# A change to a kernel

A Trainium2 kernel in raw Bass. Each change is traced through the code before it is run; then its result is given, and at the end why.

## The reference

~~~python
import numpy as np
import jax
import jax.numpy as jnp
def _softmax(x, axis=-1):
    return jax.nn.softmax(x, axis=axis)
def _gelu(x):
    return jax.nn.gelu(x, approximate=True)
def _silu(x):
    return jax.nn.silu(x)
def _sigmoid(x):
    return jax.nn.sigmoid(x)
def _layernorm(x, axis=-1, eps=1e-05):
    m = jnp.mean(x, axis=axis, keepdims=True)
    v = jnp.var(x, axis=axis, keepdims=True)
    return (x - m) / jnp.sqrt(v + eps)
def _scatter_add(tgt, idx, src, axis=0):
    return tgt.at[idx].add(src)
def _segment_sum(src, seg, n):
    return jax.ops.segment_sum(src, seg, n)
kernel_name = 'mk_seq_postln_d1_jaxref_r4_b8af93'
def setup_inputs(seed: int=0):
    np.random.seed(seed)
    _w = jnp.asarray
    def _L0_attn_setup():
        import jax, jax.numpy as jnp
        import numpy as np
        OFFSETS = sorted(set(range(0, 33)) | {48, 64, 96, 128, 192, 64, 96, 128, 192, 256, 384})
        B, N, D, H = (2, 512, 256, 16)
        HD = D // H
        def _shift(t, delta, n):
            if delta == 0:
                return t
            if delta >= n:
                return jnp.zeros_like(t)
            return jnp.pad(t[:, :, :n - delta], ((0, 0), (0, 0), (delta, 0), (0, 0)))
        key = jax.random.key(seed)
        ks = jax.random.split(key, 4)
        x = jax.random.normal(ks[0], (B, N, D), jnp.float32)
        Wqkv = jax.random.normal(ks[1], (D, 3 * D), jnp.float32) * D ** (-0.5)
        bqkv = jnp.zeros((3 * D,), jnp.float32)
        Wout = jax.random.normal(ks[2], (D, D), jnp.float32) * D ** (-0.5)
        bout = jnp.zeros((D,), jnp.float32)
        Wgate = jax.random.normal(ks[3], (D, D), jnp.float32) * D ** (-0.5)
        bgate = jnp.full((D,), 2.0, jnp.float32)
        alphas = np.linspace(0.2, 2.0, H, dtype=np.float32)
        deltas = np.log1p(np.asarray(OFFSETS, dtype=np.float32))
        pos_bias = jnp.asarray(-deltas[:, None] * alphas[None, :], jnp.float32)
        return dict(x=x, Wqkv=Wqkv, bqkv=bqkv, Wout=Wout, bout=bout, Wgate=Wgate, bgate=bgate, pos_bias=pos_bias)
    _L0_attn_in = _L0_attn_setup()
    def _L0_ffn_setup():
        import jax, jax.numpy as jnp
        import numpy as np
        B, T, C, E, K, CAP, H = (8, 512, 256, 8, 2, 1024, 1024)
        key = jax.random.key(seed)
        ks = jax.random.split(key, 6)
        s = 0.02
        return {'x': jax.random.normal(ks[0], (B, T, C), jnp.float32), 'rw1': s * jax.random.normal(ks[1], (C, H), jnp.float32), 'rb1': jnp.zeros((H,), jnp.float32), 'rw2': s * jax.random.normal(ks[2], (H, E), jnp.float32), 'rb2': jnp.zeros((E,), jnp.float32), 'ew1': s * jax.random.normal(ks[3], (E, C, H), jnp.float32), 'eb1': jnp.zeros((E, H), jnp.float32), 'ew2': s * jax.random.normal(ks[4], (E, H, C), jnp.float32), 'eb2': jnp.zeros((E, C), jnp.float32)}
    _L0_ffn_in = _L0_ffn_setup()
    _d = {'L0_attn_x': _L0_attn_in['x'], 'L0_attn_Wqkv': _L0_attn_in['Wqkv'], 'L0_attn_bqkv': _L0_attn_in['bqkv'], 'L0_attn_Wout': _L0_attn_in['Wout'], 'L0_attn_bout': _L0_attn_in['bout'], 'L0_attn_Wgate': _L0_attn_in['Wgate'], 'L0_attn_bgate': _L0_attn_in['bgate'], 'L0_attn_pos_bias': _L0_attn_in['pos_bias'], 'L0_ffn_rw1': _L0_ffn_in['rw1'], 'L0_ffn_rb1': _L0_ffn_in['rb1'], 'L0_ffn_rw2': _L0_ffn_in['rw2'], 'L0_ffn_rb2': _L0_ffn_in['rb2'], 'L0_ffn_ew1': _L0_ffn_in['ew1'], 'L0_ffn_eb1': _L0_ffn_in['eb1'], 'L0_ffn_ew2': _L0_ffn_in['ew2'], 'L0_ffn_eb2': _L0_ffn_in['eb2']}
    _x0 = _d['L0_attn_x']
    _d['L0_attn_x'] = jax.random.normal(jax.random.fold_in(jax.random.key(seed), 1), (16, 512, 256), dtype=_x0.dtype)
    del _x0
    return _d
def reference(L0_attn_x, L0_attn_Wqkv, L0_attn_bqkv, L0_attn_Wout, L0_attn_bout, L0_attn_Wgate, L0_attn_bgate, L0_attn_pos_bias, L0_ffn_rw1, L0_ffn_rb1, L0_ffn_rw2, L0_ffn_rb2, L0_ffn_ew1, L0_ffn_eb1, L0_ffn_ew2, L0_ffn_eb2):
    def _L0_attn_ref(x, Wqkv, bqkv, Wout, bout, Wgate, bgate, pos_bias):
        import jax, jax.numpy as jnp
        import numpy as np
        OFFSETS = sorted(set(range(0, 33)) | {48, 64, 96, 128, 192, 64, 96, 128, 192, 256, 384})
        B, N, D, H = (2, 512, 256, 16)
        HD = D // H
        def _shift(t, delta, n):
            if delta == 0:
                return t
            if delta >= n:
                return jnp.zeros_like(t)
            return jnp.pad(t[:, :, :n - delta], ((0, 0), (0, 0), (delta, 0), (0, 0)))
        b, n, d = x.shape
        scale = HD ** (-0.5)
        qkv = x @ Wqkv + bqkv
        q, k, v = jnp.split(qkv, 3, axis=-1)
        q = q.reshape(b, n, H, HD).transpose(0, 2, 1, 3)
        k = k.reshape(b, n, H, HD).transpose(0, 2, 1, 3)
        v = v.reshape(b, n, H, HD).transpose(0, 2, 1, 3)
        scores = jnp.stack([jnp.einsum('bhnd,bhnd->bhn', q, _shift(k, delta, n)) for delta in OFFSETS], axis=-1) * scale
        scores = scores + pos_bias.T[None, :, None, :]
        invalid = jnp.arange(n)[:, None] < jnp.asarray(OFFSETS)[None, :]
        scores = jnp.where(invalid[None, None], -jnp.inf, scores)
        alpha = jax.nn.softmax(scores, axis=-1)
        out = jnp.zeros_like(q)
        for i, delta in enumerate(OFFSETS):
            out = out + alpha[..., i:i + 1] * _shift(v, delta, n)
        flat = out.transpose(0, 2, 1, 3).reshape(b, n, d)
        gate = jax.nn.sigmoid(x @ Wgate + bgate)
        return flat * gate @ Wout + bout
    def _L0_ffn_ref(x, rw1, rb1, rw2, rb2, ew1, eb1, ew2, eb2):
        import jax, jax.numpy as jnp
        import numpy as np
        B, T, C, E, K, CAP, H = (8, 512, 256, 8, 2, 1024, 1024)
        Bx, Tx, Cx = x.shape
        N = Bx * Tx
        logits = jax.nn.relu(x @ rw1 + rb1) @ rw2 + rb2
        vals, ids = jax.lax.top_k(logits, K)
        probs = jax.nn.softmax(vals, axis=-1)
        ids_f = ids.reshape(N * K)
        probs_f = probs.reshape(N * K)
        xr = jnp.repeat(x.reshape(N, Cx), K, axis=0)
        m = jax.nn.one_hot(ids_f, E, dtype=jnp.int32)
        pos = jnp.cumsum(m, axis=0) - 1
        pos_tok = jnp.take_along_axis(pos, ids_f[:, None], axis=1)[:, 0]
        keep = (pos_tok < CAP).astype(x.dtype)
        pos_c = jnp.clip(pos_tok, 0, CAP - 1)
        disp = jnp.zeros((E, CAP, Cx), x.dtype).at[ids_f, pos_c].add(xr * keep[:, None])
        h = jax.nn.relu(jnp.einsum('enc,ech->enh', disp, ew1) + eb1[:, None, :])
        eo = jnp.einsum('enh,ehc->enc', h, ew2) + eb2[:, None, :]
        y = eo[ids_f, pos_c] * (probs_f * keep)[:, None]
        return y.reshape(Bx, Tx, K, Cx).sum(axis=2)
    x = L0_attn_x
    x = _layernorm(x + _L0_attn_ref(x, L0_attn_Wqkv, L0_attn_bqkv, L0_attn_Wout, L0_attn_bout, L0_attn_Wgate, L0_attn_bgate, L0_attn_pos_bias), axis=-1)
    x = _layernorm(x + _L0_ffn_ref(x, L0_ffn_rw1, L0_ffn_rb1, L0_ffn_rw2, L0_ffn_rb2, L0_ffn_ew1, L0_ffn_eb1, L0_ffn_ew2, L0_ffn_eb2), axis=-1)
    return x
_drawn_inputs = setup_inputs
def setup_inputs(seed=0):
    import zlib
    import numpy as np
    out = dict(_drawn_inputs(seed))
    spreads = {'L0_attn_bqkv': (0.0, 0.1),
     'L0_attn_bout': (0.0, 0.1),
     'L0_attn_bgate': (2.0, 0.6),
     'L0_ffn_rb1': (0.0, 0.1),
     'L0_ffn_rb2': (0.0, 0.1),
     'L0_ffn_eb1': (0.0, 0.422),
     'L0_ffn_eb2': (0.0, 0.1)}
    factors = {}
    for name, (base, spread) in spreads.items():
        noise = np.random.default_rng([zlib.crc32(name.encode()), seed]).standard_normal(out[name].shape)
        drawn = base * np.exp(spread * noise) if base else spread * noise
        out[name] = jnp.asarray(drawn.astype(out[name].dtype))
    for name, factor in factors.items():
        out[name] = (out[name] * factor).astype(out[name].dtype)
    return out
~~~

## The kernel

This version passes the check below. Parts that the changes do not touch are left out, as marked.

~~~python
import concourse.bass as bass
from concourse import mybir
from contextlib import ExitStack
FP32 = mybir.dt.float32
F16 = mybir.dt.float16
U32 = mybir.dt.uint32
I32 = mybir.dt.int32
ALU = mybir.AluOpType
ACT = mybir.ActivationFunctionType
AX = mybir.AxisListType
P = 128
B, N, D, H = 16, 512, 256, 16
HD = D // H
TILES = N // P
# ... lines 15 to 18 left out
FAR_STEP = 16
E, CAP, FF = 8, 1024, 1024
# ... lines 21 to 26 stand in the diff
NEG16 = -30000.0
DROPPED = 65536.0
PAIRS = H // 2
STACK = 64
MROW = 3 * HD
KST = MROW + 1
# ... lines 33 to 36 left out
CLEARINGS = 8
# ... lines 38 to 57 left out
POOL_HEADS = (0, 2, 3, 5, 9, 11, 13, 14)
# ... lines 59 to 61 left out
class Apart:
    def __init__(self, eng, passed):
        self.eng, self.passed = eng, passed
    def wait_ge(self, sem, value):
        self.eng.wait_ge(sem, value)
        if not isinstance(value, int):
            self.eng.sem_inc(self.passed, 1)
class Batch:
    def __init__(self, i, c, width=2):
        self.i, self.c, self.width = i, c, width
    def at(self, k, plus=0):
        v = k * self.c + plus
        return v if self.i is None else self.i * (self.width * k) + v
    def half(self, k, plus=0):
        v = k * (self.c // self.width) + plus
        return v if self.i is None else self.i * k + v
    @property
    def par(self):
        return self.c % self.width
    def shift(self, d):
        return Batch(self.i, self.c + d, self.width)
    def in_range(self):
        return self.i is not None or 0 <= self.c < B
def wait(eng, sem, value):
    if not isinstance(value, int) or value > 0:
        eng.wait_ge(sem, value)
# ... lines 88 to 108 left out
    bank, before = GP[FIRST_LOOP, stage, part, k]
    it = n.shift(-AHEAD[stage])
    return bank, it.at(GP_PER, before - FIRST_LOOP * GP_PER)
def run_iterations(eng, name, head, part, tail=None):
# ... lines 113 to 129 left out
    with eng.Fori(FIRST_LOOP // 2, (LAST_LOOP + 1) // 2) as i:
        one(Batch(i, 0))
        one(Batch(i, 1))
    for c in range(LAST_LOOP + 1, B + 2):
        one(Batch(None, c))
# ... lines 135 to 140 stand in the diff
    out_rows = out.rearrange("b n d -> (b n) d")
    def dram(name, shape, dt):
        return nc.dram_tensor(name, shape, dt, kind="Internal").ap()
    bias_vec = dram("bias_vec", (H, P, P + N), FP32)
    near_vec = dram("near_vec", (H, 32, 96), F16)
# ... lines 146 to 161 stand in the diff
def attention(nc, g):
    ctx = ExitStack()
    with ctx:
        def sb(name, shape, dt):
            return ctx.enter_context(nc.sbuf_tensor(name, shape, dt))
        def pb(name, shape, dt):
# ... lines 168 to 174 stand in the diff
        pos_bias = g["pos_bias"]
        score_bias = sb("score_bias", [P, 2, PAIRS, N], FP32)
# ... lines 177 to 186 left out
        wr2 = sb("wr2", [P, HT, 2 * E], F16)
        bqk = sb("bqk", [P, 4], FP32)
        bvg = sb("bvg", [P, 2 * D], FP32)
# ... lines 190 to 198 stand in the diff
        rows32 = sb("rows32", [P, 4, N], FP32)
        qk16 = sb("qk16", [P, 2, 4, N], F16)
        qs = [sb(f"qs{i}", [P, PAIRS, N], F16) for i in range(2)]
        ks = [sb(f"ks{i}", [P, PAIRS, N], F16) for i in range(2)]
# ... lines 203 to 216 left out
        stats = sb("stats", [P, TILES, 6], FP32)
        mv = sb("mv", [P, TILES, 2], FP32)
        veps = sb("veps", [P, TILES], FP32)
# ... lines 220 to 226 stand in the diff
        top = sb("top", [P, TILES, 8], FP32)
        topi = sb("topi", [P, TILES, 8], U32)
        topf = sb("topf", [P, TILES, 2], FP32)
        onehot = sb("onehot", [P, TILES, 2, E], FP32)
        chosen = sb("chosen", [P, TILES, E], F16)
        rpos = sb("rpos", [P, TILES, E], FP32)
        rover = sb("rover", [P, TILES, E], FP32)
# ... lines 234 to 240 stand in the diff
        gp = [pb(f"gp{i}", [P, 512], FP32) for i in range(GP_BANKS)]
        st = [pb(f"st{i}", [P, 512], FP32) for i in range(ST_BANKS)]
        opv = pb("opv", [P, 2, TILES, VW], FP32)
        setup(nc, g, locals())
        sp_passed, dve_passed, pool_passed = sem("sp_passed"), sem("dve_passed"), sem("pool_passed")
# ... lines 246 to 262 left out
        rstd_ready, y_ready = sem("rstd_ready"), sem("y_ready")
        yh_ready, yl_ready, y_stored = sem("yh_ready"), sem("yl_ready"), sem("y_stored")
        hid_lo = sem("hid_lo")
# ... lines 266 to 272 stand in the diff
            return gp[bank]
        def drained(eng, n, stage, part, k):
            bank, before = gp_slot(n, stage, part, k)
            eng.wait_ge(gp_drained[bank], before + 1)
# ... lines 277 to 286 left out
        def split_done(eng, n, h):
            mine = [g for g in range(H) if (g in POOL_HEADS) == (h in POOL_HEADS)]
# ... lines 289 to 296 left out
        block = ctx.enter_context(nc.Block())
        @block.sync
        def _(sync):
            sp = Apart(sync, sp_passed)
            def load_x(n):
                wait(sp, xh_ready, n.at(1))
                wait(sp, xl_ready, n.at(1))
                sync.dma_start(xin[:, :, :], g["x_rows"][bass.ds(n.at(N), N), :].rearrange("(t p) d -> p t d", p=P)).then_inc(x_loaded, 16)
            def head(n, h):
                if not n.in_range():
                    return
# ... lines 308 to 314 stand in the diff
                    if n.i is not None or n.c > 0:
                        drained(sp, n.shift(-1), "outp", "w", 1)
                    sync.dma_start(xres[:, :, :], g["x_rows"][bass.ds(n.at(N), N), :].rearrange("(t p) d -> p t d", p=P)).then_inc(xres_loaded, 16)
            def proj(n, part):
# ... lines 319 to 321 left out
                sp.wait_ge(qk_split, n.at(4, 2 * w + 2))
                if w == 0:
                    wait(sp, stack_in[n.par], n.half(192))
# ... lines 325 to 355 left out
            def load_tables():
                for e in range(2):
                    for half in range(2):
                        r = STACK * e + 32 * half
                        sync.dma_start(near_mask[r:r + 32, :, :], window(near_vec, e, 31, 32, 64)).then_inc(tables_in, 16)
                    for gg in range(2):
                        sync.dma_start(far_mask[STACK * e:STACK * e + 32, gg, :, :], window(far_vec, e, 31, 32, 32)).then_inc(tables_in, 16)
# ... lines 363 to 372 stand in the diff
                bank, before = gp_slot(n, stage, part, k)
                wait(pe, gp_drained[bank], before)
# ... lines 375 to 387 left out
            def scores(n, h):
                p, e = h // 2, h % 2
                rows = slice(STACK * e, STACK * e + KST)
# ... lines 391 to 438 left out
            def maxp(n, part):
# ... lines 440 to 453 left out
                for e in (range(2) if part[:4] == "near" else (int(part[3]) % 2,)):
# ... lines 455 to 457 left out
                    if part[:4] == "near":
                        i = int(part[4])
                        rows = slice(r0, r0 + (2 if i == 0 else 1) * 32)
# ... lines 461 to 542 left out
            def weights(n, h):
                bank, before = st_slot(n, h, 2)
                act.wait_ge(st_drained[bank], before + 1)
                wait(act, pv_done, n.at(H, h - 1))
                nc.scalar.activation(p16[:, h % 2, 0, :], sc[:, h % 2, :], ACT.Exp)
                nc.scalar.activation(sc[:, h % 2, :], sc[:, h % 2, :], ACT.Exp).then_inc(exp_ready, 1)
            def tail(it, k):
                if head_at(it, k):
                    weights(*head_at(it, k))
                if k % 2 == 1 and head_at(it, k - 2):
                    evacuate_values(*head_at(it, k - 2))
# ... lines 554 to 623 left out
        def _(dve):
# ... lines 625 to 717 left out
            def rank(n, part):
                RS = 12
                def step(k, instruction):
                    instruction.then_inc(r_step, 1)
                    (alone if k == 2 else dve).wait_ge(r_step, n.at(RS, k))
# ... lines 723 to 739 left out
                elif part == "c":
# ... lines 741 to 746 left out
                    nc.vector.reciprocal(rprob[:, :, 0], rdiff[:, :]).then_inc(w_step, 1)
                    dve.wait_ge(r_step, n.at(RS, 6))
                    nc.vector.tensor_scalar(rover[:, :, :], rpos[:, :, :], float(CAP), DROPPED, ALU.is_ge, ALU.mult).then_inc(r_step, 1)
                    gp_done(nc.vector.tensor_tensor(taken[:, :], bank[:, E * TILES:E * (TILES + 1)], taken[:, :], ALU.add), n, "rank", "c", 0)
                    dve.wait_ge(w_step, n.at(2, 2))
                    nc.vector.tensor_tensor(rprob[:, :, 1], rexp[:, :], rprob[:, :, 0], ALU.mult).then_inc(rprob_ready, 1)
                    dve.wait_ge(r_step, n.at(RS, 7))
                    step(8, nc.vector.tensor_tensor(rpos[:, :, :], rpos[:, :, :], rover[:, :, :], ALU.add))
                    step(9, nc.vector.tensor_tensor(rpos[:, :, :], rpos[:, :, :], expert_row[:, :, :], ALU.add))
# ... lines 756 to 769 stand in the diff
                last = nc.vector.memset(near_mask[STACK * e + 32:STACK * e + 64, :, 0:32], NEG16)
            last.then_inc(mask_ready, 1)
            run_iterations(dve, "dve", head, dict(proj=proj, maxp=maxp, gate0=gate, gate=gate, outp=outp, rout=rout, rank=rank))
        @block.gpsimd
        def _(gpsimd):
# ... lines 775 to 800 left out
            def rank(n, part):
                if part[0] == "s":
                    if part == "s0":
                        if n.i is None and n.c == 0:
                            pool.wait_ge(cleared, 16 * CLEARINGS)
                        pool.wait_ge(sidx_ready, n.at(1, 1))
                        pool.wait_ge(yh_ready, n.at(1, 1))
                        pool.wait_ge(yl_ready, n.at(1, 1))
                    t = int(part[1])
                    for k in range(2):
                        nc.gpsimd.indirect_dma_start(
                            out=disp[:, :], out_offset=bass.IndirectOffsetOnAxis(ap=sidx[:, t, k:k + 1], axis=0),
                            in_=y16[:, t, :], in_offset=None, bounds_check=SLOTS - 1, oob_is_err=False).then_inc(scattered, 16)
            def gate(n, part):
                if part == "mul":
                    pool.wait_ge(og_hi, n.at(1, 1))
                    nc.gpsimd.tensor_tensor(og16[:, 1, :, :].rearrange("q t d -> q (t d)"), og[:, :, :].rearrange("q a d -> q (a d)"),
                                            og16[:, 0, :, :].rearrange("q t d -> q (t d)"), ALU.subtract).then_inc(og_lo, 1)
# ... lines 819 to 823 left out
            pool.wait_ge(scattered, 128 * B)
def setup(nc, g, a):
    with ExitStack() as ctx:
        def sem(name):
            return ctx.enter_context(nc.semaphore(name))
        ident, zero_rows = g["ident"], a["y16"]
        bias_vec, near_vec, far_vec, disp, pos_bias = g["bias_vec"], g["near_vec"], g["far_vec"], g["disp"], g["pos_bias"]
# ... lines 831 to 847 left out
        loaded, stored = sem("setup_loaded"), sem("setup_stored")
        hi, lo = sem("setup_hi"), sem("setup_lo")
        base, vec_base, vec_done, biased = sem("setup_base"), sem("vec_base"), sem("vec_done"), sem("setup_biased")
# ... lines 851 to 858 left out
        with nc.Block() as block:
            @block.sync
            def _(sp):
                for dst, src in loads:
                    sp.dma_start(dst, src, allow_slow_non_contiguous=True).then_inc(loaded, 16)
                sp.wait_ge(vec_done, 1)
                for vec, copies, src in ((bias_vec, P, vec_b), (near_vec, 32, vec_n), (far_vec, 32, vec_f)):
                    sp.dma_start(vec, src.unsqueeze(1).to_broadcast([H, copies, vec.shape[2]])).then_inc(stored, 16)
                sp.wait_ge(stored, 48)
            @block.gpsimd
            def _(pool):
# ... lines 870 to 879 left out
                nc.gpsimd.affine_select(out=ident[:, :], in_=ident[:, :], compare_op=ALU.not_equal, fill=1.0,
                                        base=0, pattern=[[-1, P]], channel_multiplier=1)
                nc.gpsimd.affine_select(out=a["before_mat"][:, :], in_=a["before_mat"][:, :], compare_op=ALU.is_gt, fill=0.0,
                                        base=0, pattern=[[1, P]], channel_multiplier=-1).then_inc(base, 1)
                count += 1
                pool.wait_ge(base, count)
                for e in range(2):
                    r = STACK * e
                    for t, rows, c0, blocks in ((a["sel_rest"], slice(r, r + 32), 0, 4), (a["sel_first"], slice(r, r + 32), 32, 3),
                                                (a["sel_first"], slice(r + 32, r + 64), 0, 1)):
                        v = t[rows, c0:c0 + 32 * blocks].rearrange("r (b q) -> r b q", q=32)
                        nc.gpsimd.affine_select(out=v, in_=v, compare_op=ALU.not_equal, fill=1.0, base=0,
                                                pattern=[[0, blocks], [-1, 32]], channel_multiplier=1).then_inc(base, 1)
# ... lines 893 to 901 stand in the diff
                act.wait_ge(loaded, 16 * len(loads))
                for src, h, _ in splits:
                    nc.scalar.activation(h, src, ACT.Copy, scale=WS).then_inc(hi, 1)
                nc.scalar.mul(a["bqk"][:, 0:2], a["bqk"][:, 0:2], HD ** -0.5)
            @block.vector
            def _(dve):
# ... lines 908 to 928 left out
def experts(nc, g):
    ROWS = 512
    GROUPS = CAP // ROWS
    RT = ROWS // P
    with ExitStack() as ctx:
        def sb(name, shape, dt):
# ... lines 935 to 955 stand in the diff
        tr_full = [sem(f"tr_full{i}") for i in range(2)]
        tr_drained = [sem(f"tr_drained{i}") for i in range(2)]
# ... lines 958 to 964 stand in the diff
                step(Batch(None, c), 1)
            with eng.Fori(1, E // 2 - 1) as i:
                for c in range(2):
                    step(Batch(i, c), 0)
                    step(Batch(i, c), 1)
            for c in range(E - 2, E):
                step(Batch(None, c), 0)
                step(Batch(None, c), 1)
        def nxt(e, gr):
            return (e, 1) if gr == 0 else (e.shift(1), 0)
        def prev(e, gr):
            return (e, 0) if gr == 1 else (e.shift(-1), 1)
        def exists(e):
            return e.i is not None or 0 <= e.c < E
        with nc.Block() as block:
            @block.sync
            def _(sp):
                def load_w1(e):
                    wait(sp, w1_lo, e.at(1))
                    sp.dma_start(w1s[:, :, :], g["ew1"].rearrange("e (c p) n -> p (e c) n", p=P)[:, bass.ds(e.at(CT), CT), :]).then_inc(w1_in, 16)
                def load_w2(e):
                    wait(sp, w2_lo, e.at(1))
# ... lines 987 to 996 stand in the diff
                load_w2(Batch(None, 0))
                load_rows(Batch(None, 0), 1)
                sp.dma_start(b2[:, :, :].rearrange("p e d -> p (e d)"), g["eb2"].rearrange("e d -> (e d)").partition_broadcast(P)).then_inc(b2_in, 16)
                def step(e, gr):
# ... lines 1001 to 1012 stand in the diff
                    pe.wait_ge(rows_in[gr], e.at(16, 16))
                    for i in range(2):
                        wait(pe, tr_drained[i], e.at(2, gr))
# ... lines 1016 to 1049 left out
                def step(e, gr):
                    up_product(e, gr)
                    if exists(nxt(e, gr)[0]):
                        transposes(*nxt(e, gr))
                    if exists(prev(e, gr)[0]):
                        down_product(*prev(e, gr))
# ... lines 1056 to 1062 left out
            def _(act):
                alone = Apart(act, act_passed)
# ... lines 1065 to 1076 left out
                def step(e, gr):
                    wait(alone, dn_full, e.at(4, 2 * gr - 2))
                    for h in range(HT):
                        alone.wait_ge(up_full, e.at(16, 8 * gr + h + 1))
                        wait(alone, h_lo, e.at(16, 8 * gr + h - 1))
                        nc.scalar.activation(h16[:, gr, 0, h, :], up[h % 4][:, :], ACT.Relu, bias=g_b1(e, h), scale=1.0 / WS)
                        nc.scalar.activation(h32[:, h % 2, :], up[h % 4][:, :], ACT.Relu, bias=g_b1(e, h), scale=1.0 / WS).then_inc(up_drained, 1)
                    if exists(nxt(e, gr)[0]):
                        row_evacuation(act, nc.scalar.copy, 1, *nxt(e, gr))
                    if exists(e.shift(1)):
                        (split_w1 if gr == 0 else split_w2)(e.shift(1))
# ... lines 1088 to 1091 left out
            def _(dve):
                def split_w1(e):
                    dve.wait_ge(w1_hi, e.at(1, 1))
                    nc.vector.scalar_tensor_tensor(w1[e.par][:, 1, :, :], w1s[:, :, :], WS, w1[e.par][:, 0, :, :], ALU.mult, ALU.subtract).then_inc(w1_lo, 1)
# ... lines 1096 to 1112 stand in the diff
                    if exists(nxt(e, gr)[0]):
                        row_evacuation(dve, nc.vector.tensor_copy, 0, *nxt(e, gr))
                    if exists(e.shift(1)):
                        (split_w1 if gr == 0 else split_w2)(e.shift(1))
                    if exists(prev(e, gr)[0]):
                        down_evacuation(*prev(e, gr))
                run(dve, step)
                down_evacuation(Batch(None, E - 1), 1)
def combine(nc, g):
    BUFS = 4
    with ExitStack() as ctx:
        def sb(name, shape, dt):
# ... lines 1125 to 1226 stand in the diff
def kernel(**inputs):
    import numpy as _np
# ... lines 1229 to 1241 left out
~~~

## The check

Each version is built for the chip and then run in the instruction-level simulator with its race detector on. The run must end, and the outputs must be finite and agree with the reference within bounds. A version can fail by a data race, a semaphore race, a deadlock, NaN or inf, wrong values, a read of memory that it has not written, or a refusal by the build. The simulator fills memory that was never written with NaN and refuses most reads of bytes that still belong to an earlier tile. The race detector takes semaphore waits and drains, with what follows from them, as order. Queue order serves between TensorE's matmuls and transposes, except in the row-tile case below; on another engine it does not order a compute instruction's write after an earlier compute instruction's read, whatever the distance. It also counts as data races, when nothing orders them, two engines on one PSUM bank and 32-partition quadrant, reads included; two matmuls from different row tiles of one tiling mode into one bank and quadrant; and two Pool instructions in which different Q7 cores both read or both write the same 16 partitions, the cores being counted from each operand's start partition. A wait on an engine's compute instruction covers its earlier compute instructions. Most reads of SBUF or PSUM bytes last written under another tensor's name are refused, padding included.

## Change 1, to the kernel above

~~~diff
--- before.py
+++ after.py
@@ -21,6 +21,9 @@
 HT = FF // P
 TOK = B * N
 SLOTS = E * CAP
+TAIL = 8
+ROW = 2 * D + TAIL
+SPARE = N
 LN_EPS = 1e-5
 WS = 64.0
 NEG = -1e30
@@ -135,6 +138,8 @@
 def head_at(it, k):
     n = it.shift(k // H)
     return (n, k % H) if n.in_range() else None
+def tail(rows, dt):
+    return rows[:, :, 2 * D:ROW].bitcast(dt)
 def build(nc, x, Wqkv, bqkv, Wout, bout, Wgate, bgate, pos_bias,
           rw1, rb1, rw2, rb2, ew1, eb1, ew2, eb2, out):
     x_rows = x.rearrange("b n d -> (b n) d")
@@ -146,16 +151,14 @@
     far_vec = dram("far_vec", (H, 32, 64), F16)
     qk_dram = [dram(f"qk_dram{i}", (4, D, N), F16) for i in range(2)]
     m_dram = [dram(f"m_dram{i}", (H, N), F16) for i in range(2)]
-    xln = dram("xln", (TOK, D), FP32)
-    disp = dram("disp", (SLOTS, 2 * D), F16)
-    eo = dram("eo", (SLOTS, D), FP32)
+    xln = dram("xln", (TOK + SPARE, D), FP32)
+    disp = dram("disp", (SLOTS, ROW), F16)
     outer = ExitStack()
     with outer:
         def keep(name, shape, dt):
             return outer.enter_context(nc.sbuf_tensor(name, shape, dt))
         ident = keep("ident", [P, P], F16)
-        gslot = keep("gslot", [P, TOK // P * 2], U32)
-        gweight = keep("gweight", [P, TOK // P * 2], FP32)
+        expert_id = keep("expert_id", [P, E], FP32)
         attention(nc, locals())
         experts(nc, locals())
         combine(nc, locals())
@@ -168,7 +171,7 @@
             return ctx.enter_context(nc.psum_tensor(name, shape, dt))
         def sem(name):
             return ctx.enter_context(nc.semaphore(name))
-        ident, gslot, gweight = g["ident"], g["gslot"], g["gweight"]
+        ident, expert_id = g["ident"], g["expert_id"]
         xln, disp, qk_dram = g["xln"], g["disp"], g["qk_dram"]
         m_dram = g["m_dram"]
         bias_vec, near_vec, far_vec = g["bias_vec"], g["near_vec"], g["far_vec"]
@@ -190,9 +193,9 @@
         bo = sb("bo", [P, D], FP32)
         br1 = sb("br1", [P, HT], FP32)
         br2 = sb("br2", [P, TILES, E], FP32)
-        expert_id = sb("expert_id", [P, E], FP32)
         expert_row = sb("expert_row", [P, TILES, E], FP32)
         taken = sb("taken", [P, E], FP32)
+        token_id = sb("token_id", [P, TILES], FP32)
         xin = sb("xin", [P, TILES, D], FP32)
         x16 = sb("x16", [P, 2, TILES, D], F16)
         featT = sb("featT", [P, 2, CT, N], F16)
@@ -220,7 +223,7 @@
         halfneg = sb("halfneg", [P, TILES], FP32)
         rstd = sb("rstd", [P, TILES], FP32)
         nmr = sb("nmr", [P, TILES], FP32)
-        y16 = sb("y16", [P, TILES, 2 * D], F16)
+        y16 = sb("y16", [P, TILES, ROW], F16)
         hid16 = sb("hid16", [P, 2, HT, N], F16)
         oden = sb("oden", [P, TILES * H, HD], FP32)
         lg = sb("lg", [P, TILES, E], FP32)
@@ -234,7 +237,6 @@
         rprod = sb("rprod", [P, TILES, 2, E], FP32)
         rslot = sb("rslot", [P, TILES, 2], FP32)
         sidx = sb("sidx", [P, TILES, 2], U32)
-        rkeep = sb("rkeep", [P, TILES, 2], FP32)
         rdiff = sb("rdiff", [P, TILES], FP32)
         rexp = sb("rexp", [P, TILES], FP32)
         rprob = sb("rprob", [P, TILES, 2], FP32)
@@ -266,7 +268,7 @@
         r_step, w_step, chosen_ready = sem("r_step"), sem("w_step"), sem("chosen_ready")
         diff_ready, rexp_ready, sidx_ready = sem("diff_ready"), sem("rexp_ready"), sem("sidx_ready")
         scattered, cleared = sem("scattered"), sem("cleared")
-        tables_in, mask_ready = sem("tables_in"), sem("mask_ready")
+        tables_in, mask_ready, spare_in = sem("tables_in"), sem("mask_ready"), sem("spare_in")
         def full(eng, n, stage, part, k):
             bank, before = gp_slot(n, stage, part, k)
             eng.wait_ge(gp_full[bank], before + 1)
@@ -308,7 +310,7 @@
                 if n.i is None and n.c == 0 and 1 <= h <= CLEARINGS:
                     rows = slice((h - 1) * SLOTS // CLEARINGS, h * SLOTS // CLEARINGS)
                     sync.dma_start(disp[rows, :].rearrange("(b p t) d -> p b (t d)", p=P, t=TILES),
-                                   y16[:, :, :].rearrange("p t d -> p (t d)").unsqueeze(1).to_broadcast([P, SLOTS // CLEARINGS // P // TILES, 2 * TILES * D])).then_inc(cleared, 16)
+                                   y16[:, :, :].rearrange("p t d -> p (t d)").unsqueeze(1).to_broadcast([P, SLOTS // CLEARINGS // P // TILES, TILES * ROW])).then_inc(cleared, 16)
                 if h == 0 and n.shift(2).in_range() and not (n.i is None and n.c + 2 >= B):
                     load_x(n.shift(2))
                 if h == 9:
@@ -363,10 +365,12 @@
                 for e in range(2):
                     sync.dma_start(score_bias[:, e, :, :], window(bias_vec, e, P - 1, P, N)).then_inc(tables_in, 16)
             load_x(Batch(None, 0))
+            sync.dma_start(xln[TOK:TOK + SPARE, :], g["x_rows"][0:SPARE, :]).then_inc(spare_in, 16)
             load_tables()
             load_x(Batch(None, 1))
             run_iterations(sync, "sp", head, dict(proj=proj, maxp=maxp, outp=outp))
             sp.wait_ge(y_stored, 16 * B)
+            sp.wait_ge(spare_in, 16)
         @block.tensor
         def _(pe):
             def unit(n, stage, part, k):
@@ -756,14 +760,12 @@
                     step(10, nc.vector.tensor_tensor(rprod[:, :, :, :], onehot[:, :, :, :], rpos[:, :, :].unsqueeze(2).to_broadcast([P, TILES, 2, E]), ALU.mult))
                     step(11, nc.vector.tensor_reduce(rslot[:, :, :], rprod[:, :, :, :], AX.X, ALU.add))
                     wait(dve, scattered, n.at(128))
-                    nc.vector.tensor_copy(sidx[:, :, :], rslot[:, :, :]).then_inc(sidx_ready, 1)
-                    nc.vector.tensor_scalar(gslot[:, bass.ds(n.at(2 * TILES), 2 * TILES)], rslot[:, :, :].rearrange("q t k -> q (t k)"),
-                                            float(SLOTS - 1), None, ALU.min)
-                    nc.vector.tensor_scalar(rkeep[:, :, :], rslot[:, :, :], float(SLOTS), None, ALU.is_lt).then_inc(r_step, 1)
-                    dve.wait_ge(r_step, n.at(RS, 12))
+                    nc.vector.tensor_copy(sidx[:, :, :], rslot[:, :, :])
+                    nc.vector.tensor_copy(tail(y16, U32)[:, :, 0], token_id[:, :])
                     dve.wait_ge(rprob_ready, n.at(1, 1))
-                    nc.vector.tensor_tensor(gweight[:, bass.ds(n.at(2 * TILES), 2 * TILES)], rprob[:, :, :].rearrange("q t k -> q (t k)"),
-                                            rkeep[:, :, :].rearrange("q t k -> q (t k)"), ALU.mult)
+                    nc.vector.tensor_copy(tail(y16, FP32)[:, :, 1:3], rprob[:, :, :])
+                    nc.vector.tensor_copy(tail(y16, FP32)[:, :, 3], topf[:, :, 0]).then_inc(sidx_ready, 1)
+                    nc.vector.tensor_scalar(token_id[:, :], token_id[:, :], float(N), None, ALU.add).then_inc(r_step, 1)
             rprob_ready = sem("rprob_ready")
             dve.wait_ge(tables_in, 160)
             for e in range(2):
@@ -893,9 +895,11 @@
                         count += 1
                         pool.wait_ge(base, count)
                 for e in range(E):
-                    nc.gpsimd.memset(a["expert_id"][:, e:e + 1], float(e))
+                    nc.gpsimd.memset(g["expert_id"][:, e:e + 1], float(e))
                     nc.gpsimd.memset(a["expert_row"][:, :, e:e + 1], float(e * CAP))
                 nc.gpsimd.memset(a["taken"][:, :], 0.0)
+                nc.gpsimd.iota(a["token_id"][:, :], pattern=[[P, TILES]], base=0, channel_multiplier=1, allow_small_or_imprecise_dtypes=True)
+                nc.gpsimd.iota(tail(zero_rows, U32)[:, :, 0], pattern=[[1, TILES]], base=TOK, channel_multiplier=TILES)
                 nc.gpsimd.memset(a["halfneg"][:, :], -0.5)
             @block.scalar
             def _(act):
@@ -935,21 +939,25 @@
             return ctx.enter_context(nc.sbuf_tensor(name, shape, dt))
         def sem(name):
             return ctx.enter_context(nc.semaphore(name))
-        ident, disp, eo = g["ident"], g["disp"], g["eo"]
+        ident, disp, xln, expert_id = g["ident"], g["disp"], g["xln"], g["expert_id"]
         w1s, w2s = sb("w1s", [P, CT, FF], FP32), sb("w2s", [P, HT, D], FP32)
         w1 = [sb(f"w1_{i}", [P, 2, CT, FF], F16) for i in range(2)]
         w2 = [sb(f"w2_{i}", [P, 2, HT, D], F16) for i in range(2)]
         b1 = sb("b1", [P, E, HT], FP32)
         b2 = sb("b2", [P, E, D], FP32)
-        rows = sb("rows", [P, 2, RT, 2 * D], F16)
+        rows = sb("rows", [P, 2, RT, ROW], F16)
         rowsT = sb("rowsT", [P, 2, 2, CT, ROWS], F16)
         h32 = sb("h32", [P, 2, ROWS], FP32)
         h16 = sb("h16", [P, 2, 2, HT, ROWS], F16)
         y = sb("y", [P, 2, RT, D], FP32)
+        place = sb("place", [P, 2, RT], U32)
+        first = sb("first", [P, 2, RT], FP32)
+        second = sb("second", [P, 2, RT], FP32)
+        weight = sb("weight", [P, 2, RT], FP32)
         tr = [ctx.enter_context(nc.psum_tensor(f"tr{i}", [P, 512], FP32)) for i in range(2)]
         up = [ctx.enter_context(nc.psum_tensor(f"up{i}", [P, 512], FP32)) for i in range(4)]
         dn = [ctx.enter_context(nc.psum_tensor(f"dn{i}", [P, 512], FP32)) for i in range(2)]
-        act_passed = sem("experts_act_passed")
+        act_passed, pool_passed = sem("experts_act_passed"), sem("experts_pool_passed")
         b1_in, b2_in, w1_in, w2_in = sem("b1_in"), sem("b2_in"), sem("w1_in"), sem("w2_in")
         w1_hi, w1_lo, w2_hi, w2_lo = sem("w1_hi"), sem("w1_lo"), sem("w2_hi"), sem("w2_lo")
         rows_in = [sem(f"rows_in{i}") for i in range(2)]
@@ -958,7 +966,9 @@
         up_full, up_drained = sem("up_full"), sem("up_drained")
         h_lo = sem("h_lo")
         dn_full, dn_drained = sem("dn_full"), sem("dn_drained")
-        y_out = [sem(f"y_out{i}") for i in range(2)]
+        place_ready, w_part, w_ready = sem("place_ready"), sem("w_part"), sem("w_ready")
+        y_ready = sem("expert_y_ready")
+        y_added = [sem(f"y_added{i}") for i in range(2)]
         def run(eng, step):
             for c in range(2):
                 step(Batch(None, c), 0)
@@ -987,10 +997,9 @@
                     sp.dma_start(w2s[:, :, :], g["ew2"].rearrange("e (c p) n -> p (e c) n", p=P)[:, bass.ds(e.at(HT), HT), :]).then_inc(w2_in, 16)
                 def load_rows(e, gr):
                     wait(sp, tr_full[1], e.at(2, gr - 1))
+                    wait(sp, w_ready, e.at(2, gr - 1))
+                    wait(sp, place_ready, e.at(2, gr - 1))
                     sp.dma_start(rows[:, gr, :, :], disp[bass.ds(e.at(CAP, gr * ROWS), ROWS), :].rearrange("(t p) d -> p t d", p=P)).then_inc(rows_in[gr], 16)
-                def store(e, gr):
-                    sp.wait_ge(dn_drained, e.at(4, 2 * gr + 2))
-                    sp.dma_start(eo[bass.ds(e.at(CAP, gr * ROWS), ROWS), :].rearrange("(t p) d -> p t d", p=P), y[:, gr, :, :]).then_inc(y_out[gr], 16)
                 load_rows(Batch(None, 0), 0)
                 load_w1(Batch(None, 0))
                 sp.dma_start(b1[:, :, :], g["eb1"].rearrange("e (h p) -> p e h", p=P), allow_slow_non_contiguous=True).then_inc(b1_in, 16)
@@ -1001,12 +1010,32 @@
                     if exists(e.shift(1)):
                         (load_w1 if gr == 0 else load_w2)(e.shift(1))
                         load_rows(e.shift(1), gr)
+                run(sp, step)
+            @block.gpsimd
+            def _(gpsimd):
+                pool = Apart(gpsimd, pool_passed)
+                def places(e, gr):
+                    pool.wait_ge(rows_in[gr], e.at(16, 16))
+                    wait(pool, y_added[gr], e.at(16 * RT))
+                    nc.gpsimd.tensor_copy(place[:, gr, :], tail(rows[:, gr, :, :], U32)[:, :, 0]).then_inc(place_ready, 1)
+                def add(e, gr):
+                    if gr == 0:
+                        for i in range(2):
+                            wait(pool, y_added[i], e.at(16 * RT))
+                    pool.wait_ge(y_ready, e.at(2, gr + 1))
+                    pool.wait_ge(place_ready, e.at(2, gr + 1))
+                    for t in range(RT):
+                        nc.gpsimd.indirect_dma_start(out=xln[:, :], out_offset=bass.IndirectOffsetOnAxis(ap=place[:, gr, t:t + 1], axis=0),
+                                                     in_=y[:, gr, t, :], in_offset=None, bounds_check=TOK + SPARE - 1, oob_is_err=True,
+                                                     compute_op=ALU.add).then_inc(y_added[gr], 16)
+                def step(e, gr):
+                    places(e, gr)
                     if exists(prev(e, gr)[0]):
-                        store(*prev(e, gr))
-                run(sp, step)
-                store(Batch(None, E - 1), 1)
+                        add(*prev(e, gr))
+                run(gpsimd, step)
+                add(Batch(None, E - 1), 1)
                 for i in range(2):
-                    sp.wait_ge(y_out[i], 16 * E)
+                    pool.wait_ge(y_added[i], 16 * RT * E)
             @block.tensor
             def _(pe):
                 def transposes(e, gr):
@@ -1096,17 +1125,34 @@
                 def split_w2(e):
                     dve.wait_ge(w2_hi, e.at(1, 1))
                     nc.vector.scalar_tensor_tensor(w2[e.par][:, 1, :, :], w2s[:, :, :], WS, w2[e.par][:, 0, :, :], ALU.mult, ALU.subtract).then_inc(w2_lo, 1)
+                def weights(e, gr):
+                    dve.wait_ge(rows_in[gr], e.at(16, 16))
+                    mine = expert_id[:, bass.ds(e.at(1), 1)].to_broadcast([P, RT])
+                    kept = tail(rows[:, gr, :, :], FP32)
+                    nc.vector.tensor_tensor(first[:, gr, :], kept[:, :, 3], mine, ALU.is_equal)
+                    nc.vector.tensor_tensor(second[:, gr, :], kept[:, :, 3], mine, ALU.not_equal).then_inc(w_part, 1)
+                    dve.wait_ge(w_part, e.at(4, 2 * gr + 1))
+                    nc.vector.tensor_tensor(first[:, gr, :], first[:, gr, :], kept[:, :, 1], ALU.mult)
+                    nc.vector.tensor_tensor(second[:, gr, :], second[:, gr, :], kept[:, :, 2], ALU.mult).then_inc(w_part, 1)
+                    dve.wait_ge(w_part, e.at(4, 2 * gr + 2))
+                    nc.vector.tensor_tensor(weight[:, gr, :], first[:, gr, :], second[:, gr, :], ALU.add).then_inc(w_ready, 1)
                 def down_evacuation(e, gr):
                     for u in range(2):
                         dve.wait_ge(dn_full, e.at(4, 2 * gr + u + 1))
-                        wait(dve, y_out[gr], e.at(16))
+                        wait(dve, y_added[gr], e.at(16 * RT))
                         nc.vector.scalar_tensor_tensor(y[:, gr, 2 * u:2 * u + 2, :], dn[u][:, :].rearrange("p (t d) -> p t d", t=2), 1.0 / WS,
                                                        b2[:, bass.ds(e.at(1), 1), :].to_broadcast([P, 2, D]), ALU.mult, ALU.add).then_inc(dn_drained, 1)
+                    dve.wait_ge(dn_drained, e.at(4, 2 * gr + 2))
+                    dve.wait_ge(w_ready, e.at(2, gr + 1))
+                    for t in range(RT):
+                        last = nc.vector.tensor_scalar(y[:, gr, t, :], y[:, gr, t, :], weight[:, gr, t:t + 1], None, ALU.mult)
+                    last.then_inc(y_ready, 1)
                 row_evacuation(dve, nc.vector.tensor_copy, 0, Batch(None, 0), 0)
                 split_w1(Batch(None, 0))
                 split_w2(Batch(None, 0))
                 dve.wait_ge(b2_in, 16)
                 def step(e, gr):
+                    weights(e, gr)
                     for h in range(HT):
                         dve.wait_ge(up_drained, e.at(16, 8 * gr + h + 1))
                         nc.vector.tensor_tensor(h16[:, gr, 1, h, :], h32[:, h % 2, :], h16[:, gr, 0, h, :], ALU.subtract).then_inc(h_lo, 1)
@@ -1125,102 +1171,74 @@
             return ctx.enter_context(nc.sbuf_tensor(name, shape, dt))
         def sem(name):
             return ctx.enter_context(nc.semaphore(name))
-        gslot, gweight, xln, eo = g["gslot"], g["gweight"], g["xln"], g["eo"]
-        K2 = 2 * TILES
-        idx, wt = sb("idx", [P, BUFS, K2], U32), sb("wt", [P, BUFS, K2], FP32)
+        xln = g["xln"]
         res = sb("res", [P, BUFS, TILES, D], FP32)
-        got = sb("got", [P, BUFS, K2, D], FP32)
         stats, mv = sb("stats2", [P, BUFS, TILES, 6], FP32), sb("mv2", [P, BUFS, TILES, 2], FP32)
         veps, halfneg = sb("veps2", [P, BUFS, TILES], FP32), sb("halfneg2", [P, TILES], FP32)
-        rstd = sb("rstd2", [P, BUFS, TILES], FP32)
+        rstd, nmr = sb("rstd2", [P, BUFS, TILES], FP32), sb("nmr2", [P, BUFS, TILES], FP32)
         res_in = [sem(f"res_in{i}") for i in range(BUFS)]
-        got_in = [sem(f"got_in{i}") for i in range(BUFS)]
         stored = [sem(f"stored{i}") for i in range(BUFS)]
-        idx_ready, half_ready = sem("idx_ready"), sem("half_ready")
-        dve_passed, pool_passed = sem("combine_dve_passed"), sem("combine_pool_passed")
-        wt_ready, added, c_stats, c_var, c_veps, c_rstd, c_done = (sem(s) for s in ("wt_ready", "added", "c_stats", "c_var", "c_veps", "c_rstd", "c_done"))
-        def run(eng, step):
-            for c in range(BUFS):
-                step(Batch(None, c, BUFS))
-            with eng.Fori(1, B // BUFS - 1) as i:
-                for c in range(BUFS):
-                    step(Batch(i, c, BUFS))
-            for c in range(B - BUFS, B + 2):
-                step(Batch(None, c, BUFS))
+        half_ready = sem("half_ready")
+        c_stats, c_var, c_veps, c_rstd, c_nmr, c_done = (sem(s) for s in ("c_stats", "c_var", "c_veps", "c_rstd", "c_nmr", "c_done"))
         def rows_of(t, n):
-            return t[bass.ds(n.at(N), N), :].rearrange("(t p) d -> p t d", p=P)
+            return t[n * N:(n + 1) * N, :].rearrange("(t p) d -> p t d", p=P)
         with nc.Block() as block:
             @block.sync
             def _(sp):
                 def load(n):
-                    wait(sp, stored[n.par], n.half(16))
-                    sp.dma_start(res[:, n.par, :, :], rows_of(xln, n)).then_inc(res_in[n.par], 16)
+                    b = n % BUFS
+                    if n >= BUFS:
+                        sp.wait_ge(stored[b], 16 * (n // BUFS))
+                    sp.dma_start(res[:, b, :, :], rows_of(xln, n)).then_inc(res_in[b], 16)
                 def store(n):
-                    sp.wait_ge(c_done, n.at(TILES, TILES))
-                    sp.dma_start(rows_of(g["out_rows"], n), res[:, n.par, :, :]).then_inc(stored[n.par], 16)
-                def step(n):
-                    if n.shift(-2).in_range():
-                        store(n.shift(-2))
-                    if n.i is not None or n.c + 2 < B:
-                        load(n.shift(2))
-                for c in range(2):
-                    load(Batch(None, c, BUFS))
-                run(sp, step)
-                for i in range(BUFS):
-                    sp.wait_ge(stored[i], 16 * (B // BUFS))
+                    b = n % BUFS
+                    sp.wait_ge(c_done, TILES * (n + 1))
+                    sp.dma_start(rows_of(g["out_rows"], n), res[:, b, :, :]).then_inc(stored[b], 16)
+                for n in range(BUFS - 1):
+                    load(n)
+                for n in range(B):
+                    if n >= 1:
+                        store(n - 1)
+                    if n + BUFS - 1 < B:
+                        load(n + BUFS - 1)
+                store(B - 1)
+                for b in range(BUFS):
+                    sp.wait_ge(stored[b], 16 * (B // BUFS))
             @block.gpsimd
-            def _(gpsimd):
-                pool = Apart(gpsimd, pool_passed)
+            def _(pool):
                 nc.gpsimd.memset(halfneg[:, :], -0.5).then_inc(half_ready, 1)
                 pool.wait_ge(half_ready, 1)
-                def inverse_deviation(n):
-                    wait(pool, c_rstd, n.at(1))
-                    pool.wait_ge(c_var, n.at(TILES, TILES))
-                    nc.gpsimd.tensor_scalar(veps[:, n.par, :], mv[:, n.par, :, 1], LN_EPS, 0.0, ALU.add, ALU.max).then_inc(c_veps, 1)
-                    pool.wait_ge(c_veps, n.at(1, 1))
-                    nc.gpsimd.tensor_tensor(rstd[:, n.par, :], veps[:, n.par, :], halfneg[:, :], ALU.pow).then_inc(c_rstd, 1)
-                def step(n):
-                    if n.in_range():
-                        wait(pool, added, n.at(K2, -(BUFS - 1) * K2))
-                        nc.gpsimd.tensor_copy(idx[:, n.par, :], gslot[:, bass.ds(n.at(K2), K2)]).then_inc(idx_ready, 1)
-                        pool.wait_ge(idx_ready, n.at(1, 1))
-                        for k in range(K2):
-                            nc.gpsimd.indirect_dma_start(out=got[:, n.par, k, :], out_offset=None, in_=eo[:, :],
-                                                         in_offset=bass.IndirectOffsetOnAxis(ap=idx[:, n.par, k:k + 1], axis=0)).then_inc(got_in[n.par], 16)
-                    if n.shift(-2).in_range():
-                        inverse_deviation(n.shift(-2))
-                run(gpsimd, step)
+                for n in range(B):
+                    b = n % BUFS
+                    pool.wait_ge(c_var, TILES * (n + 1))
+                    if n >= BUFS:
+                        pool.wait_ge(c_done, TILES * (n - BUFS + 1))
+                    nc.gpsimd.tensor_scalar(veps[:, b, :], mv[:, b, :, 1], LN_EPS, 0.0, ALU.add, ALU.max).then_inc(c_veps, 1)
+                    nc.gpsimd.tensor_scalar(nmr[:, b, :], mv[:, b, :, 0], -1.0, 0.0, ALU.mult, ALU.add).then_inc(c_veps, 1)
+                    pool.wait_ge(c_veps, 2 * n + 2)
+                    nc.gpsimd.tensor_tensor(rstd[:, b, :], veps[:, b, :], halfneg[:, :], ALU.pow).then_inc(c_rstd, 1)
+                    pool.wait_ge(c_rstd, n + 1)
+                    nc.gpsimd.tensor_tensor(nmr[:, b, :], nmr[:, b, :], rstd[:, b, :], ALU.mult).then_inc(c_nmr, 1)
             @block.vector
             def _(dve):
-                alone = Apart(dve, dve_passed)
-                def normalise(n):
-                    dve.wait_ge(c_rstd, n.at(1, 1))
+                for n in range(B):
+                    b = n % BUFS
+                    dve.wait_ge(res_in[b], 16 * (n // BUFS + 1))
                     for t in range(TILES):
-                        nc.vector.tensor_scalar(res[:, n.par, t, :], res[:, n.par, t, :], mv[:, n.par, t, 0:1], rstd[:, n.par, t:t + 1],
-                                                ALU.subtract, ALU.mult).then_inc(c_done, 1)
-                def add(n):
-                    nc.vector.tensor_copy(wt[:, n.par, :], gweight[:, bass.ds(n.at(K2), K2)]).then_inc(wt_ready, 1)
-                    dve.wait_ge(wt_ready, n.at(1, 1))
-                    dve.wait_ge(res_in[n.par], n.half(16, 16))
-                    dve.wait_ge(got_in[n.par], n.half(16 * K2, 16 * K2))
-                    for k in range(2):
-                        for t in range(TILES):
-                            if k:
-                                dve.wait_ge(added, n.at(K2, t + 1))
-                            nc.vector.scalar_tensor_tensor(res[:, n.par, t, :], got[:, n.par, 2 * t + k, :], wt[:, n.par, 2 * t + k:2 * t + k + 1],
-                                                           res[:, n.par, t, :], ALU.mult, ALU.add).then_inc(added, 1)
+                        nc.vector.bn_stats(stats[:, b, t, :], res[:, b, t, :]).then_inc(c_stats, 1)
+                    dve.wait_ge(c_stats, TILES * (n + 1))
+                    if n >= BUFS:
+                        dve.wait_ge(c_nmr, n - BUFS + 1)
                     for t in range(TILES):
-                        dve.wait_ge(added, n.at(K2, TILES + t + 1))
-                        nc.vector.bn_stats(stats[:, n.par, t, :], res[:, n.par, t, :]).then_inc(c_stats, 1)
-                    alone.wait_ge(c_stats, n.at(TILES, TILES))
+                        nc.vector.bn_aggr(mv[:, b, t, :], stats[:, b, t, :]).then_inc(c_var, 1)
+            @block.scalar
+            def _(act):
+                for n in range(B):
+                    b = n % BUFS
+                    act.wait_ge(c_nmr, n + 1)
                     for t in range(TILES):
-                        nc.vector.bn_aggr(mv[:, n.par, t, :], stats[:, n.par, t, :]).then_inc(c_var, 1)
-                def step(n):
-                    if n.in_range():
-                        add(n)
-                    if n.shift(-2).in_range():
-                        normalise(n.shift(-2))
-                run(dve, step)
+                        nc.scalar.activation(res[:, b, t, :], res[:, b, t, :], ACT.Identity, bias=nmr[:, b, t:t + 1],
+                                             scale=rstd[:, b, t:t + 1]).then_inc(c_done, 1)
 _INS = ["x", "Wqkv", "bqkv", "Wout", "bout", "Wgate", "bgate", "pos_bias"]
 _FFN = ["rw1", "rb1", "rw2", "rb2", "ew1", "eb1", "ew2", "eb2"]
 _NAMES = [f"L0_attn_{n}" for n in _INS] + [f"L0_ffn_{n}" for n in _FFN]
~~~

### Trace

1. The diff's hunks, in order.
   - Constants: `TAIL = 8`, `ROW = 520`, `SPARE = 512`; helper `tail` bitcasts columns 512:520.
   - DRAM: `xln` gains 512 rows, `disp` rows become 520 wide, `eo` goes. `gslot` and `gweight` go; `expert_id` moves to the outer stack.
   - Attention: new `token_id`, wider `y16`, `rkeep` removed, semaphore `spare_in`; the clearing DMA is widened and a DMA fills the spare rows.
   - DVE `rank`: the `sidx` copy loses its increment, three copies replace the `gslot`/`rkeep`/`gweight` writes, then `token_id` is advanced.
   - Setup: two iotas.
   - Experts: `place`, `first`, `second`, `weight`; Pool accumulates into `xln`; DVE `weights`; `store` goes.
   - Combine: gathers go, static loops, ScalarE normalises.

2. Tail layout. A row is 520 fp16 = 1040 bytes and the tail starts at byte 1024, both multiples of 4, so the 32-bit views are element-aligned. Eight fp16 make four words: token, two probabilities, first expert id. The space change is 64 bytes per partition for `y16` in attention, and small in experts; no sum is needed. ScalarE's own `def tail(it, k)` sits inside `_(act)` and does not shadow the helper in the DVE or Pool functions.

3. Who writes the tail before the clearing DMA? The iota writes word 0 with `TOK + 4p + t`, 8192 to 8703, all below `TOK + SPARE`. Words 1 to 3 rely on the zero fill of `zero_rows`, whose lines are left out. If that fill is on Pool before `pool.wait_ge(base, count)`, the iota comes after it; where it stands is unseen and no verdict rests on it. Word 0 is unique inside each 512-row group, since the clearing pattern is `(b p t)` with 512 rows per b.

4. Is the tail overwritten while a scatter reads it? For batch n, `wait(dve, scattered, n.at(128))` precedes the copies; 8 scatters of 16 make 128 per batch. The clearing DMAs for n = 0 are a separate reader: rank depends on logits computed from `y16`, whose earlier overwrite after the clearing lies in left-out lines. The scatter on Pool waits `sidx_ready` at n + 1, now raised by the fourth copy, and that completion covers the earlier copies. This direction is ordered.

5. `token_id` on DVE, instruction by instruction:
   - a: `tensor_copy(sidx, rslot)`, no increment.
   - b: `tensor_copy(tail(y16, U32)[:, :, 0], token_id[:, :])`, no increment; it reads `token_id`.
   - `dve.wait_ge(rprob_ready, n.at(1, 1))`.
   - c: copy of `rprob`.
   - d: copy of `topf`, `.then_inc(sidx_ready, 1)`.
   - e: `tensor_scalar(token_id, token_id, float(N), None, ALU.add).then_inc(r_step, 1)`; it writes `token_id`.
   
   Is b's read finished before e's write? The only wait between them is on `rprob_ready`. That is raised by `tensor_tensor(rprob[:, :, 1], ...)`, issued before steps 8 to 11, hence before b; its n + 1 says nothing of b. d's increment of `sidx_ready` is not waited on by DVE before e. For n = 0 the counts are rprob_ready 1 (raised earlier), r_step 11 at b, and no wait on anything at or after b.

6. Does queue order help? The check states that outside TensorE it does not order a write after an earlier read, whatever the distance, so copies c and d in between are no order. The Trainium skill's VectorE page says the DRAIN between Vector instructions is a start-to-start gap, not a data-visibility fence. The same rank code puts `dve.wait_ge(r_step, n.at(RS, 7))` between the read of `rpos` for `rover` and the write to `rpos`. The pair b/e has no such wait, in batch 0, a middle batch, or batch 15. It is a read and a later write of the same 4 fp32 per partition with nothing between: likely a data race.

7. The next read of `token_id`, in batch n + 1, comes after step waits of at least 12(n + 1) + 7, and r_step reaches 12(n + 1) only by e. So the read after write across batches is ordered. r_step still counts 12 per batch, and the removed wait at 12 leaves no unmatched count.

8. Expert pipeline, deadlock. `load_rows(e, gr)` waits w_ready and place_ready at 2e + gr - 1; the first two calls give -1 and 0 and are skipped. For (1, 0) the value is 1, met by `weights(0, 0)` and `places(0, 0)`. `places(1, 0)` needs y_added[0] = 64, met by the four DMAs of `add(0, 0)` issued in the preceding Pool step, whose y_ready 1 comes from DVE step (0, 1). No cycle shows.

9. Accumulating DMAs. A token chooses an expert once, so real rows do not repeat within an expert, and `add(e, 0)` waits for both groups of e - 1. Spare rows repeat between groups 0 and 1 of one expert; `places(e + 1, 0)` waits y_added[0] = 64(e + 1) before `add(e, 1)`. For expert 7 no such call comes before the final `add(Batch(None, E - 1), 1)`, so `add(7, 0)` and `add(7, 1)` may overlap on spare rows. That needs expert 7 to hold fewer than 512 rows, so it depends on the data. Their weights are zero if the unseen fill is zero.

10. `weights` on DVE: `first` and `second` are multiplied after w_part 4e + 2gr + 1 and added after + 2, so both directions are waited on. Later reuse of `weight` follows y_added through the evacuation of the same group.

11. Combine. `bn_stats` of n = 4 rewrites `stats[0]`; its `res_in[0] >= 32` follows the load after `stored[0] >= 16`, hence c_done, c_nmr and c_var of batch 0, which covers the earlier `bn_aggr` read. `nmr[0]` at n = 4 waits c_done >= 4, after ScalarE's reads. These are ordered.

12. Weighing: the `token_id` read and in-place add in `rank` are unordered in every batch, starting in attention, ahead of anything in experts. The expert 7 overlap is only possible and comes later. The values would likely be right on in-order execution, but the detector should name the pair first. The forecast is a data race on `token_id`.

Verdict before the run: it fails with a data race (chance of passing: 9 in 100).

### Result

The version produced NaN or inf.

~~~text
NonfiniteError: y16 has 9 nan elements, 0.013521634615384616%
~~~

## Trying a fix

Nine of 0.0135 % is 66560 = 128 x 520 elements: one `y16[:, t, :]`, the source of a scatter. The change copies fp32 `rprob` into words 1 and 2 of the tail, but the scatter reads the row as fp16. The low half of a probability is then mantissa bits; where its bits 14 to 10 are all ones it reads as NaN or inf. About 256/32 = 8 are expected, so the data is sound and its type is wrong. `load_rows` repeats the slip. The row has to travel as 32-bit integers on both sides: `disp` is declared U32, and the clearing, scatter and load take U32 views, without rounding the weights. Separately, steps 5 and 6 found the unordered `token_id` read and add; a wait on `sidx_ready` mends that.

~~~diff
--- before.py
+++ after.py
@@ -153,5 +153,5 @@
     m_dram = [dram(f"m_dram{i}", (H, N), F16) for i in range(2)]
     xln = dram("xln", (TOK + SPARE, D), FP32)
-    disp = dram("disp", (SLOTS, ROW), F16)
+    disp = dram("disp", (SLOTS, ROW // 2), U32)
     outer = ExitStack()
     with outer:
@@ -311,5 +311,5 @@
                     rows = slice((h - 1) * SLOTS // CLEARINGS, h * SLOTS // CLEARINGS)
                     sync.dma_start(disp[rows, :].rearrange("(b p t) d -> p b (t d)", p=P, t=TILES),
-                                   y16[:, :, :].rearrange("p t d -> p (t d)").unsqueeze(1).to_broadcast([P, SLOTS // CLEARINGS // P // TILES, TILES * ROW])).then_inc(cleared, 16)
+                                   y16[:, :, :].bitcast(U32).rearrange("p t d -> p (t d)").unsqueeze(1).to_broadcast([P, SLOTS // CLEARINGS // P // TILES, TILES * ROW // 2])).then_inc(cleared, 16)
                 if h == 0 and n.shift(2).in_range() and not (n.i is None and n.c + 2 >= B):
                     load_x(n.shift(2))
@@ -766,4 +766,5 @@
                     nc.vector.tensor_copy(tail(y16, FP32)[:, :, 1:3], rprob[:, :, :])
                     nc.vector.tensor_copy(tail(y16, FP32)[:, :, 3], topf[:, :, 0]).then_inc(sidx_ready, 1)
+                    dve.wait_ge(sidx_ready, n.at(1, 1))
                     nc.vector.tensor_scalar(token_id[:, :], token_id[:, :], float(N), None, ALU.add).then_inc(r_step, 1)
             rprob_ready = sem("rprob_ready")
@@ -813,5 +814,5 @@
                         nc.gpsimd.indirect_dma_start(
                             out=disp[:, :], out_offset=bass.IndirectOffsetOnAxis(ap=sidx[:, t, k:k + 1], axis=0),
-                            in_=y16[:, t, :], in_offset=None, bounds_check=SLOTS - 1, oob_is_err=False).then_inc(scattered, 16)
+                            in_=y16[:, t, :].bitcast(U32), in_offset=None, bounds_check=SLOTS - 1, oob_is_err=False).then_inc(scattered, 16)
             def gate(n, part):
                 if part == "mul":
@@ -1000,5 +1001,5 @@
                     wait(sp, w_ready, e.at(2, gr - 1))
                     wait(sp, place_ready, e.at(2, gr - 1))
-                    sp.dma_start(rows[:, gr, :, :], disp[bass.ds(e.at(CAP, gr * ROWS), ROWS), :].rearrange("(t p) d -> p t d", p=P)).then_inc(rows_in[gr], 16)
+                    sp.dma_start(rows[:, gr, :, :].bitcast(U32), disp[bass.ds(e.at(CAP, gr * ROWS), ROWS), :].rearrange("(t p) d -> p t d", p=P)).then_inc(rows_in[gr], 16)
                 load_rows(Batch(None, 0), 0)
                 load_w1(Batch(None, 0))
~~~

Integer elements have no NaN; each row is still 1040 bytes, now 260 words on both sides, so no DMA casts. The new wait counts the copy of `topf`, which covers the earlier read of `token_id`, and leaves every count as it was. Risks: a left-out use of `disp` as F16, a refusal of a view, and step 9's overlap of expert 7's two groups on spare rows, which the data decides. A pass is more likely than not. Chance of passing: 70 in 100.

The patched version passed the check.

The run confirms that the NaN report is gone; it was not a run on a chip. The U32 views move the same bytes, so that part only quiets the check. "Has to travel as 32-bit integers" is too strong: pairs of F16 values could also carry the weights. No run tested the `load_rows` view alone, so it is not proven needed by a run. Step 9's overlap stays open.

## Why change 1 failed

The deciding rule, that "NaN or inf" fails a version even in a tensor that is not an output, comes from the check and the message. Before the change `gweight` kept the weights in an FP32 tensor, outside the scattered rows.

Only the checker objects: the Trainium skill's DMA page makes an ordinary copy a memcpy and ties casting to differing dtypes; both sides here were F16.

The trace in hindsight. Step 2 stopped short. It closed the tail with "so the 32-bit views are element-aligned" and never asked what those words are when the scatter reads them as F16. Step 4 took up that scatter, but only its order. `y16 = sb("y16", [P, TILES, ROW], F16)`, the FP32 copy and the scatter's uncast `in_` were all printed, and the check lists "NaN or inf" among the failures.

Steps 6 and 12, on the facts of step 5, called the `token_id` pair a race. By the check's rule the pair is unordered, but the first run reported the NaN instead, so step 12's forecast of the failure was wrong. The patched version adds a wait between the two.

Step 9's possible overlap of `add(7, 0)` and `add(7, 1)` on spare rows stays in the patched version. `combine` reads only the first `TOK` rows, so it cannot alter the output. Steps 7 and 8 recount correctly.

Step 10 gives a wrong reason for the reuse of `weight`: DVE waits on `y_added` only inside `down_evacuation`, and there for the expert before. The order comes from the `w_part` waits in the group's next `weights`, on instructions issued after the evacuation, which cover its earlier reads.

To carry over. When a change packs words of another type into a float tensor, look at each later read under the float dtype and ask whether an element can be a NaN or inf pattern: under F16 the low half of an FP32 value can, small nonnegative integers cannot. Alignment and ordering do not answer that.
